# A change to a kernel

A Trainium2 kernel in raw Bass. Each change is traced through the code before it is run; then its result is given, and at the end why.

## The inputs

From the reference program:

~~~python
kernel_name = 'mk_vit_tower_cls_d2_tok_img1024_r4_776dd8'
~~~

The reference program's inputs, by name, type and shape:

~~~text
x: float32 [16, 3, 256, 256]
cls_tok: float32 [1, 1, 256]
L0_tok_learnable_weights: float32 [3]
L0_attn_Wq: float32 [256, 256]
L0_attn_Wk: float32 [256, 64]
L0_attn_Wv: float32 [256, 64]
L0_attn_Wo: float32 [256, 256]
L0_ffn_router_w: float32 [256, 4]
L0_ffn_router_b: float32 [4]
L0_ffn_w1: float32 [4, 256, 1024]
L0_ffn_w3: float32 [4, 256, 1024]
L0_ffn_w2: float32 [4, 1024, 256]
L1_attn_W_kqv: float32 [256, 768]
L1_attn_b_kqv: float32 [768]
L1_attn_W_proj: float32 [256, 256]
L1_attn_b_proj: float32 [256]
L1_attn_slopes: float32 [16]
L1_ffn_w_gate: float32 [1024, 256]
L1_ffn_w_up: float32 [1024, 256]
L1_ffn_w_down: float32 [256, 1024]
~~~

## The kernel

This version passes the check below. Parts that the changes do not touch are left out, as marked.

~~~python
import itertools
from contextlib import ExitStack
import numpy as np
import concourse.bass as bass
from concourse import mybir
ALU = mybir.AluOpType
ACT = mybir.ActivationFunctionType
AX = mybir.AxisListType
F32 = mybir.dt.float32
F16 = mybir.dt.float16
BF16 = mybir.dt.bfloat16
P = 128
B, CH, HW = 16, 3, 256
D = HW
NT = 2 * B + 1
CLS = 2 * B
NTOK = NT * P
PAD = 4
WP = HW + 2 * PAD
# ... lines 20 to 25 stand in the diff
        step(it * 2, 0, False)
        step(it * 2 + 1, 1, False)
    for n in range(2 * pairs, count):
        step(n, n % 2, n == count - 1)
class Scope:
    def __init__(self, nc, ctx, stage):
        self.nc, self.ctx, self.stage, self.sems = nc, ctx, stage, []
    def sb(self, name, shape, dt):
        return self.ctx.enter_context(self.nc.sbuf_tensor(f"{self.stage}_{name}", shape, dt))
    def ps(self, name, shape, dt=F32):
        return self.ctx.enter_context(self.nc.psum_tensor(f"{self.stage}_{name}", shape, dt))
    def sem(self, name):
        sem = self.ctx.enter_context(self.nc.semaphore(f"{self.stage}_{name}"))
        self.sems.append(sem)
        return sem
    def block(self):
        self.ctx.callback(self.clear)
        return self.ctx.enter_context(self.nc.Block())
    def clear(self):
        with self.nc.Block() as block:
            @block.sync
# ... lines 47 to 85 stand in the diff
        pads = s.sem("pads_zeroed")
        rows_zero = s.sem("expert_rows_zeroed")
# ... lines 88 to 350 stand in the diff
        self.MEAN = s.sb("MEAN", [P, NT], F32)
        self.DIFF = s.sb("DIFF", [P, NT], F32)
        self.VAR = s.sb("VAR", [P, NT], F32)
        self.STD = s.sb("STD", [P, NT], F32)
        self.RSTD = s.sb("RSTD", [P, NT], F32)
        self.stat = s.sem("stat_step")
        self.std = s.sem("std_ready")
    def vector(self, nc, dve):
        ST, MEAN, DIFF, VAR, stat = self.ST, self.MEAN, self.DIFF, self.VAR, self.stat
        nc.vector.tensor_tensor(MEAN[:], ST[:, :, 1], ST[:, :, 4], ALU.add)
        nc.vector.tensor_tensor(DIFF[:], ST[:, :, 1], ST[:, :, 4], ALU.subtract)
        nc.vector.tensor_tensor(VAR[:], ST[:, :, 2], ST[:, :, 5], ALU.add).then_inc(stat, 1)
# ... lines 363 to 369 left out
        nc.vector.reciprocal(self.RSTD[:], self.STD[:]).then_inc(stat, 1)
        dve.wait_ge(stat, 4)
    def scalar(self, nc, act):
        act.wait_ge(self.stat, 3)
        nc.scalar.activation(self.STD[:], self.VAR[:], ACT.Sqrt).then_inc(self.std, 1)
# ... lines 375 to 382 left out
KEY = HW
# ... lines 384 to 413 left out
        for bank in self.place[use]:
# ... lines 415 to 423 left out
def after(eng, sem, count):
    if not isinstance(count, int) or count > 0:
        eng.wait_ge(sem, count)
def image_steps(step, first=None):
# ... lines 428 to 433 left out
def attention(nc, stage, H, ST, w, wo, sel_q, sel_k, ident, blockdiag, stack_q, stack_k, rope=None, alibi=None):
# ... lines 435 to 449 left out
    with ExitStack() as ctx:
# ... lines 451 to 459 left out
        RAWO = s.sb("RAWO", [P, 2, D], F32)
        WH, WL = s.sb("WH", [P, 2, NCOL], F16), s.sb("WL", [P, 2, NCOL], F16)
        WOH, WOL = s.sb("WOH", [P, 2, D], F16), s.sb("WOL", [P, 2, D], F16)
        SELK = s.sb("SELK", [KR, 2, 4, P], F16)
# ... lines 464 to 467 left out
        MBD = s.sb("MBD", [P, NH, VW], F32)
# ... lines 469 to 511 left out
        consts = [(SELK[:], sel_k), (MBD[:], blockdiag), (RAWO[:], wo.rearrange("(k p) f -> p k f", p=P))]
# ... lines 513 to 540 left out
        c_in = s.sem("const_in")
# ... lines 542 to 623 left out
        def _(sp):
            for dst, src in firsts_:
                sp.dma_start(dst, src).then_inc(f_in, 16)
            for dst, src in consts:
                sp.dma_start(dst, src).then_inc(c_in, 16)
            if causal:
                sp.wait_ge(k_zero, 1)
                sp.wait_ge(bias_step, 6)
                for par in range(2):
                    for row, part in enumerate((AH, AL)):
                        a = 64 * par + 48 + row
                        sp.dma_start(AUG[a:a + 1, :, :], part[:, par, :]).then_inc(aug_in, 16)
# ... lines 636 to 639 left out
            def cls_values(m, par):
                after(sp, vbd, m - 1)
                sp.dma_start(VCB[:, par], VCD[m:m + 1, :].broadcast_to([P, NV])).then_inc(vcb[par], 16)
# ... lines 643 to 646 left out
            def query_stack(m, buf):
# ... lines 648 to 650 left out
                for src, blocks, ready in ((RH, (0, 1), rh), (RL, (2,), rl)):
                    sp.wait_ge(ready, m + 1)
                    for u in range(2):
                        rows = slice(64 * u, 64 * u + 64)
                        for b in blocks:
                            a = 64 * u + b * HD
                            if causal:
                                sp.dma_start(QS[a:a + HD, buf], src[rows]).then_inc(qs, 16)
# ... lines 659 to 672 left out
            def step(n):
                if alive(n):
                    max_rows(n, n % 3)
                if n == -2:
                    cls_values_out()
                if alive(n + 1):
                    cls_values(n + 1, (n + 1) % 2)
                if alive(n + 2):
                    query_stack(n + 2, (n + 2) % 3)
                    key_stack(n + 2, (n + 2) % 3)
            image_steps(step)
        @block.gpsimd
        def _(pool):
# ... lines 686 to 722 left out
            def add_bias(m):
# ... lines 724 to 726 left out
                two = slice(m * 2, m * 2 + 2)
# ... lines 728 to 758 left out
            def first(n):
# ... lines 760 to 786 left out
        def _(act):
# ... lines 788 to 858 left out
            def first(n):
# ... lines 860 to 920 left out
        def _(pe):
# ... lines 922 to 929 left out
            def weights(c, width):
# ... lines 931 to 1020 left out
            def half(h, rows):
# ... lines 1022 to 1243 left out
            def first(n):
# ... lines 1245 to 1254 left out
        def _(dve):
# ... lines 1256 to 1358 left out
            def score_max(m, u):
# ... lines 1360 to 1365 left out
                if causal and c == 0:
                    first, src = 4 * g, slot[:].rearrange("p a (h t) -> p a h t", t=P)
                else:
                    first, src = 2 * g, slot[:].rearrange("p a (h t) -> p a h t", t=KEY)
                out = MX[:, c].rearrange("p (u q) -> p u q", u=2)[:, :, first:first + (4 if causal and c == 0 else 2)]
                nc.vector.tensor_reduce(out, src, AX.X, ALU.max).then_inc(mx, 1)
            def part(a):
# ... lines 1373 to 1421 left out
            def add_out(m):
# ... lines 1423 to 1427 left out
                two = slice(m * 2, m * 2 + 2)
# ... lines 1429 to 1432 left out
            def first(n):
# ... lines 1434 to 1530 left out
def experts(nc, H, ST, XS, ident, router_w, router_b, w1, w3, w2, moe_sq, moe_rows):
    with ExitStack() as ctx:
# ... lines 1533 to 1560 left out
        M = s.sb("M", [P, NT, E4], F32)
        SUMS = s.sb("SUMS", [P, 2, 32 + NT, E4], F32)
# ... lines 1563 to 1578 left out
        c_in = s.sem("const_in")
# ... lines 1580 to 1616 left out
        def halves(m):
            e, kind = m // 3, m % 3
            return [a[:, e * 2048:(e + 1) * 2048] for a in ((W1H, W1L), (W3H, W3L), (W2H, W2L))[kind]]
# ... lines 1620 to 1640 left out
            def step(j, par):
                if not isinstance(j, int) or j + 2 < NBLK:
                    sp.wait_ge(xt, j + 1)
                    load(j + 2, par)
                if not isinstance(j, int) or j >= 1:
                    store(j - 1, 1 - par)
# ... lines 1647 to 1668 left out
        def _(act):
# ... lines 1670 to 1688 left out
            def high(j, par, fp):
                act.wait_ge(prod, j * 4 + fp + 1)
                if fp == 0 and (not isinstance(j, int) or j >= 2):
                    act.wait_ge(yf, j - 1)
                nc.scalar.activation(GH[:, par, 2 * fp:2 * fp + 2], GF[:, fp % 2].rearrange("p (f t) -> p f t", f=2), ACT.Copy).then_inc(gh, 1)
# ... lines 1694 to 1699 left out
            def step(j, par):
                silu(j, 0)
                if not isinstance(j, int) or j + 1 < NBLK:
                    x_high(j + 1, 1 - par)
                silu(j, 1)
                high(j, par, 0)
                silu(j, 2)
                high(j, par, 1)
                silu(j, 3)
                high(j, par, 2)
                if not isinstance(j, int) or j >= 1:
                    y_copy(j - 1, 1 - par)
                high(j, par, 3)
# ... lines 1713 to 1778 left out
            def step(j, par):
                e = expert(j)
                before = not isinstance(j, int) or j >= 1
                if before:
                    e1 = expert(j - 1)
                pe.wait_ge(xl, j + 1)
                up(j, par, 0, e)
                if not isinstance(j, int) or j + 1 < NBLK:
                    turn(j + 1, 1 - par)
                up(j, par, 1, e)
                if before:
                    down(j - 1, 1 - par, 0, e1)
                up(j, par, 2, e)
                if before:
                    down(j - 1, 1 - par, 1, e1)
                up(j, par, 3, e)
# ... lines 1795 to 1799 left out
        def _(dve):
# ... lines 1801 to 1867 left out
            dve.sem_inc(slots, 1)
# ... lines 1869 to 1872 left out
            dve.sem_inc(table, 1)
            for m in range(NM):
                hi, lo = halves(m)
                dve.wait_ge(wh, m + 1)
                nc.vector.scalar_tensor_tensor(out=lo, in0=RAW[:, m % 2], scalar=WS, in1=hi, op0=ALU.mult, op1=ALU.subtract).then_inc(wl, 1)
            def x_low(j, par):
                dve.wait_ge(xh, j + 1)
                nc.vector.tensor_tensor(XTL[:, par], PT[:], XTH[:, par], ALU.subtract).then_inc(xl, 1)
# ... lines 1881 to 1886 left out
            def low(j, par, fp):
                dve.wait_ge(gh, j * 4 + fp + 1)
                nc.vector.tensor_tensor(GL[:, par, 2 * fp:2 * fp + 2], GF[:, fp % 2].rearrange("p (f t) -> p f t", f=2), GH[:, par, 2 * fp:2 * fp + 2], ALU.subtract).then_inc(gl, 1)
            x_low(0, 0)
            def step(j, par):
                product(j, 0)
                if not isinstance(j, int) or j + 1 < NBLK:
                    x_low(j + 1, 1 - par)
                product(j, 1)
                low(j, par, 0)
                product(j, 2)
                low(j, par, 1)
                product(j, 3)
                low(j, par, 2)
                low(j, par, 3)
# ... lines 1902 to 1911 left out
def bit_ffn(nc, H, ST, wg, wu, wd, ident):
    with ExitStack() as ctx:
# ... lines 1914 to 1917 left out
        ONES = s.sb("ONES", [P, P], F32)
# ... lines 1919 to 1925 left out
        XS = s.sb("XS", [P, NT], F32)
# ... lines 1927 to 1949 left out
        wq = s.sem("weight_step")
# ... lines 1951 to 1982 left out
        def after(eng, sem, count):
            if not isinstance(count, int) or count > 0:
                eng.wait_ge(sem, count)
# ... lines 1986 to 1991 left out
        def _(pool):
            pool.memset(ONES[:], 1.0).then_inc(ones, 1)
# ... lines 1994 to 1997 left out
            def x_integers(t, par):
                pool.wait_ge(xr, t + 1)
                after(pool, xp, t - 1)
                pool.tensor_tensor(XI[:, par], XR[:, par], MAG[:].broadcast_to([P, D]), ALU.subtract).then_inc(xi, 1)
            def u_integers(t, par):
                pool.wait_ge(ur, t + 1)
                after(pool, up_, t - 1)
                pool.tensor_tensor(UI[:, par], UR[:, par], MAG[:].broadcast_to([P, F]), ALU.subtract).then_inc(ui, 1)
            def step(k, odd):
                if live(k - 1):
                    u_integers(k - 1, (odd + 1) % 2)
                if live(k + 2):
                    x_integers(k + 2, odd % 2)
# ... lines 2011 to 2014 left out
        def _(act):
            st.scalar(nc, act)
            for m in range(3):
# ... lines 2018 to 2020 left out
                nc.scalar.activation(UR[:].rearrange("p a f -> p (a f)"), RAW[:, m], ACT.Abs, accum_out=WSUM[:, m:m + 1]).then_inc(ws, 1)
            act.wait_ge(ws, 3)
            act.wait_ge(wq, 2)
            for m in range(3):
                nc.scalar.activation(RAW[:, m], RAW[:, m], ACT.Copy, scale=WINV[:, m:m + 1], bias=MAGIC).then_inc(wr, 1)
            def x_round(t, par):
                after(act, xi, t - 1)
                nc.scalar.activation(XR[:, par], XA[:, t], ACT.Copy, scale=XS[:, bass.ds(t, 1)], bias=MAGIC).then_inc(xr, 1)
            def turn_x(t, par):
                act.wait_ge(xp, t + 1)
                after(act, up, t - 1)
                nc.scalar.activation(XT[:, par], PX[:], ACT.Copy).then_inc(xt, 1)
            def step(k, odd):
                par, other = odd % 2, (odd + 1) % 2
                if live(k):
                    act.wait_ge(gate, k + 1)
                    after(act, u, k)
                    nc.scalar.activation(SG[:], PG[:].rearrange("p a f -> p (a f)"), ACT.Silu, scale=XG[:, 0, bass.ds(k, 1)]).then_inc(sg, 1)
                if live(k - 1):
                    act.wait_ge(q2, 5 * (k - 1) + 4)
                    after(act, ui, k - 2)
                    nc.scalar.activation(UR[:, other], U[:, other], ACT.Copy, scale=Q2[:, other, 3:4], bias=MAGIC).then_inc(ur, 1)
                if live(k - 2):
                    act.wait_ge(up_, k - 1)
                    after(act, yf, k - 3)
                    nc.scalar.activation(UT[:, par], PT[:], ACT.Copy).then_inc(ut, 1)
                if live(k + 1):
                    turn_x(k + 1, other)
                if live(k + 2):
                    x_round(k + 2, par)
# ... lines 2051 to 2056 left out
        def _(pe):
            pe.wait_ge(ones, 1)
            pe.wait_ge(ws, 3)
            nc.tensor.matmul(PM[:, 0:3], ONES[:], WSUM[:, 0:3], start=True, stop=True).then_inc(wtot, 1)
# ... lines 2061 to 2087 left out
            def step(k, odd):
                par, other = odd % 2, (odd + 1) % 2
                if live(k):
                    gate_up(k, par)
                if live(k - 3):
                    down(k - 3, other)
                if live(k - 2):
                    turn_u(k - 2, par)
                if live(k + 1):
                    turn_x(k + 1, other)
# ... lines 2098 to 2101 left out
        def _(dve):
# ... lines 2103 to 2118 left out
            nc.vector.tensor_reduce(XM[:], XA[:], AX.X, ALU.max, apply_absolute_value=True).then_inc(q1, 1)
# ... lines 2120 to 2122 left out
            nc.vector.reciprocal(XS[:], XM[:]).then_inc(q1, 1)
# ... lines 2124 to 2127 left out
            nc.vector.tensor_scalar(XS[:], XS[:], 127.0, None, ALU.mult).then_inc(q1, 1)
# ... lines 2129 to 2132 left out
            def product(t, par):
# ... lines 2134 to 2136 left out
                nc.vector.scalar_tensor_tensor(out=U[:, par], in0=PU[:].rearrange("p a f -> p (a f)"), scalar=XG[:, 1, bass.ds(t, 1)], in1=SG[:],
                                               op0=ALU.mult, op1=ALU.mult).then_inc(u, 1)
                dve.wait_ge(u, t + 1)
                nc.vector.tensor_reduce(Q2[:, par, 0:1], U[:, par], AX.X, ALU.max, apply_absolute_value=True).then_inc(q2, 1)
# ... lines 2141 to 2143 left out
                nc.vector.reciprocal(Q2[:, par, 2:3], Q2[:, par, 1:2]).then_inc(q2, 1)
                dve.wait_ge(q2, 5 * t + 3)
                nc.vector.tensor_scalar(Q2[:, par, 3:4], Q2[:, par, 2:3], 127.0, None, ALU.mult).then_inc(q2, 1)
                nc.vector.tensor_scalar(WORTH[:, bass.ds(t, 1)], Q2[:, par, 1:2], WMEAN[:, 2:3], None, ALU.mult).then_inc(q2, 1)
            def step(k, odd):
                if live(k):
                    product(k, odd % 2)
                if live(k - 3):
                    t = k - 3
                    dve.wait_ge(q2, 5 * t + 5)
# ... lines 2154 to 2166 stand in the diff
                  alibi=(slopes, positions, b_at1, b_cols, bo_at1, masks))
        bit_ffn(nc, H, ST, wg, wu, wd, ident)
        store(nc, H, out)
def store(nc, H, out):
    with ExitStack() as ctx:
        s = Scope(nc, ctx, "out")
        out_done = s.sem("out_done")
        block = s.block()
        @block.sync
        def _(sp):
            sp.dma_start(out[:, 0, :], H[0:B, CLS, :]).then_inc(out_done, 16)
# ... lines 2178 to 2190 stand in the diff
def rope_order():
    c, par, d, p = np.meshgrid(np.arange(2), np.arange(2), np.arange(HD // 2), np.arange(NPAIR), indexing="ij")
    return ((2 * p + par) * HD + 2 * d + c).reshape(-1)
def pair_rows():
# ... lines 2195 to 2203 stand in the diff
    def select(rows_in, high, low):
        m = np.zeros((rows_in, 2, 4, P), np.float16)
        for i in range(4):
            for par in range(2):
                for d in range(HD):
                    src = d * 4 + i if rows_in < P else par * 64 + d * 4 + i
                    for blk in high:
                        m[src, 0, i, 64 * par + blk * HD + d] = 1
                    for blk in low:
                        m[src, 1, i, 64 * par + blk * HD + d] = 1
        return m
    c["sel_q"] = np.zeros((P, 2, 2, NPAIR, P), np.float16)
    for half, par, d, p in itertools.product(range(2), range(2), range(HD // 2), range(NPAIR)):
        for a, blocks in enumerate(((0, 1), (2,))):
            for blk in blocks:
                c["sel_q"][par * 64 + d * 8 + p, a, half, p, 64 * par + blk * HD + 8 * half + d] = 1
    c["sel_k0"] = select(4 * HD, (0, 2), (1,))
    c["sel_k1"] = select(P, (0, 2), (1,))
# ... lines 2222 to 2235 left out
    for par in range(2):
# ... lines 2237 to 2267 left out
    vit_tower(nc, out=out, **aps)
    r = run_bass_kernel_spmd(nc, [arrays], core_ids=[0])
    return r.results[0]["out"]
~~~

## The check

Each version is built for the chip and then run in the instruction-level simulator with its race detector on. The run must end, and the outputs must be finite and agree with the reference within bounds. A version can fail by a data race, a semaphore race, a deadlock, NaN or inf, wrong values, a read of memory that it has not written, or a refusal by the build. The simulator fills memory that was never written with NaN and refuses most reads of bytes that still belong to an earlier tile. The race detector takes semaphore waits and drains, with what follows from them, as order. Queue order serves between TensorE's matmuls and transposes, except in the row-tile case below; on another engine it does not order a compute instruction's write after an earlier compute instruction's read, whatever the distance. It also counts as data races, when nothing orders them, two engines on one PSUM bank and 32-partition quadrant, reads included; two matmuls from different row tiles of one tiling mode into one bank and quadrant; and two Pool instructions in which different Q7 cores both read or both write the same 16 partitions, the cores being counted from each operand's start partition. A wait on an engine's compute instruction covers its earlier compute instructions. Most reads of SBUF or PSUM bytes last written under another tensor's name are refused, padding included.

## Change 1, to the kernel above

~~~diff
--- before.py
+++ after.py
@@ -20,6 +20,9 @@
 EPS = 1e-5
 STEPS = B
 CR = 16
+F_LAP, F_SEVEN, F_LEFT, F_RIGHT, F_DIFF2, F_ONE = 0, 1, 2, 4, 6, 7
+_DIFF, _SMOOTH = (1, 0, -1), (1, 2, 1)
+FILTERS = ((1, -4, 1), (1,) * 7, _SMOOTH, _DIFF, tuple(-t for t in _SMOOTH), _DIFF, tuple(2 * t for t in _DIFF), (1,))
 def run_steps(eng, step, count=STEPS):
     pairs = (count - 1) // 2
     with eng.Fori(0, pairs) as it:
@@ -47,39 +50,36 @@
             def _(sp):
                 for sem in self.sems:
                     sp.sem_clear(sem)
-def tokenizer(nc, H, ST, XS, x, cls_tok, learn, c16, cd, cw):
+def tokenizer(nc, H, ST, XS, x, cls_tok, learn, bands, less, cw):
     with ExitStack() as ctx:
         s = Scope(nc, ctx, "tok")
         X = s.sb("X", [P, B, CH, 2, HW], F32)
-        C16 = s.sb("C16", [P, 10, P], F16)
-        CD = s.sb("CD", [P, 6, P], F16)
+        BAND = s.sb("BAND", [P, 2, len(FILTERS), HW], F16)
+        LESS = s.sb("LESS", [P, P], F16)
         CW = s.sb("CW", [P, 2, HW], F32)
-        M = s.sb("M", [P, 6, 2, WP], F32)
+        M = s.sb("M", [P, 6, 2, HW], F32)
         MH = s.sb("MH", [P, 6, 2, WP], F16)
         ML = s.sb("ML", [P, 6, 2, WP], F16)
-        S1 = s.sb("S1", [P, 2, WP], F32)
-        U4 = s.sb("U4", [P, 2, WP], F32)
-        T3 = H[:, 24:28, :].rearrange("p (j c) w -> p j c w", c=2)
-        U7 = H[:, 28:32, :].rearrange("p (j c) w -> p j c w", c=2)
-        T3H, T3L, U7H, U7L = (H[:, 6 * i:6 * i + 6, :].bitcast(F16).rearrange("p j (c w) -> p j c w", c=2) for i in range(4))
-        GX2 = s.sb("GX2", [P, 2, 512], F32)
-        GY2 = s.sb("GY2", [P, 2, 512], F32)
-        DV = s.sb("DV", [P, 2, 2, HW], F32)
-        DW = s.sb("DW", [P, 2, 2, HW], F32)
+        VH = s.sb("VH", [P, 2, 2, HW], F16)
+        VL = s.sb("VL", [P, 2, 2, HW], F16)
+        G2 = s.sb("G2", [P, 2, 2, 2, HW], F32)
+        DW = s.sb("DW", [P, 512], F32)
         SUMS = s.sb("SUMS", [P, 3, 6], F32)
         SC1 = s.sb("SC1", [P, 4], F32)
         SC2 = s.sb("SC2", [P, 4], F32)
-        SCORE = s.sb("SCORE", [P, B * CH], F32)
+        SCORE = s.sb("SCORE", [P, 2, CH], F32)
         WT = s.sb("WT", [P, B, CH], F32)
-        TOT = s.sb("TOT", [P, B], F32)
-        RT = s.sb("RT", [P, B], F32)
+        TOT = s.sb("TOT", [P, 2], F32)
         LW = s.sb("LW", [P, CH], F32)
         LS = s.sb("LS", [P, 4], F32)
         LE = s.sb("LE", [P, CH], F32)
         ONES = s.sb("ONES", [P, P], F32)
         ZERO = s.sb("ZERO", [P, 2, D], F32)
         CLSROW = s.sb("CLSROW", [B, D], F32)
-        G = [[s.ps(f"{n}{k}", [P, 512]) for k in range(2)] for n in ("gx", "gy", "lp", "box")]
+        PB = s.ps("pb", [P, 2, 512])
+        PA = [s.ps(f"pa{q}", [P, 2, 512]) for q in range(2)]
+        PE_ = s.ps("pe", [P, 512])
+        PSC = s.ps("psc", [P, 512])
         x_in = [s.sem("x_in0"), s.sem("x_in1")]
         const_in = s.sem("const_in")
         small_in = s.sem("small_in")
@@ -88,263 +88,294 @@
         prob = s.sem("prob_ready")
         prob16 = s.sem("prob_rounded")
         split = s.sem("prob_split")
-        row2 = s.sem("row_pair_sum")
-        row3 = s.sem("row_121_sum")
-        row4 = s.sem("row_four_sum")
-        row6 = s.sem("row_six_sum")
-        row7 = s.sem("row_seven_sum")
-        t3h, t3l = s.sem("row_121_high"), s.sem("row_121_low")
-        u7h, u7l = s.sem("row_seven_high"), s.sem("row_seven_low")
-        full = [s.sem(f"{n}_full") for n in ("gx", "gy", "lp", "box")]
+        b_full = s.sem("laplace_and_rows_full")
+        a_full = s.sem("gradients_full")
+        e_full = s.sem("deviation_full")
+        v_hi, v_lo = s.sem("seven_high"), s.sem("seven_low")
+        lp_sum = s.sem("laplace_summed")
         sq = s.sem("squares_ready")
-        lp_sum = s.sem("laplace_summed")
         e2 = s.sem("edge_squared")
         edge = s.sem("edge_summed")
-        dev = s.sem("deviation_ready")
         devw = s.sem("deviation_weighted")
         var = s.sem("variance_summed")
-        comb = s.sem("score_step")
+        part = s.sem("score_part")
+        comb = s.sem("score_ready")
+        tot = s.sem("score_totals")
+        wstep = s.sem("weight_step")
+        weights = s.sem("weights_ready")
+        first_in = s.sem("first_channel_in")
+        mixed = s.sem("second_channel_in")
+        token = s.sem("tokens_ready")
+        learn_step = s.sem("learn_step")
         exps = s.sem("learn_exp")
-        wsm = s.sem("weight_step")
-        tot = s.sem("totals_ready")
-        fused = s.sem("fuse_step")
-        score_part = s.sem("score_part")
+        cls_zero = s.sem("cls_zeroed")
+        cls_row = s.sem("cls_row_in")
         block = s.block()
         x_v = x.rearrange("b s (c p) w -> b p s c w", p=P)
+        def image_loop(step):
+            for n in range(B):
+                step(n, n % 2, n == 0, n == B - 1)
         @block.sync
         def _(sp):
-            sp.dma_start(C16[:], c16).then_inc(const_in, 16)
-            sp.dma_start(CD[:], cd).then_inc(const_in, 16)
-            sp.dma_start(CW[:], cw).then_inc(const_in, 16)
-            sp.dma_start(CLSROW[:], cls_tok[0].broadcast_to([B, D])).then_inc(small_in, 16)
-            sp.dma_start(LW[:], learn.rearrange("(a c) -> a c", a=1).broadcast_to([P, CH])).then_inc(small_in, 16)
             def load(n, par):
                 for c in range(CH):
                     sp.dma_start(X[:, n, c], x_v[n, :, c]).then_inc(x_in[par], 16)
             load(0, 0)
+            sp.dma_start(BAND[:], bands).then_inc(const_in, 16)
+            sp.dma_start(LESS[:], less).then_inc(const_in, 16)
+            sp.dma_start(CW[:], cw).then_inc(const_in, 16)
             load(1, 1)
+            sp.dma_start(CLSROW[:], cls_tok[0].broadcast_to([B, D])).then_inc(small_in, 16)
+            sp.dma_start(LW[:], learn.rearrange("(a c) -> a c", a=1).broadcast_to([P, CH])).then_inc(small_in, 16)
             with sp.Fori(1, B // 2) as it:
                 for par in range(2):
                     sp.wait_ge(x_in[par], it * 16 * CH)
                     load(it * 2 + par, par)
-            sp.wait_ge(pads, 4)
+            sp.wait_ge(pads, 6)
             with sp.Fori(0, NBLK) as j:
                 sp.dma_start(XS[bass.ds(j * BS, BS), :].rearrange("(c p) d -> p c d", p=P), ZERO[:]).then_inc(rows_zero, 16)
             sp.wait_ge(rows_zero, 16 * NBLK)
         @block.gpsimd
         def _(pool):
-            pool.memset(M[:, :, :, 0:PAD], 0.0).then_inc(pads, 1)
-            pool.memset(M[:, :, :, PAD + HW:WP], 0.0).then_inc(pads, 1)
+            pool.sem_inc(split, CR)
+            for half in (MH, ML):
+                pool.memset(half[:, :, :, 0:PAD], 0.0).then_inc(pads, 1)
+                pool.memset(half[:, :, :, PAD + HW:WP], 0.0).then_inc(pads, 1)
             pool.memset(ONES[:], 1.0).then_inc(pads, 1)
             pool.memset(ZERO[:], 0.0).then_inc(pads, 1)
-            pool.wait_ge(pads, 4)
-            def front(k, j):
-                pool.wait_ge(prob, k + 1)
-                pool.wait_ge(row6, CR + k)
-                pool.tensor_tensor(S1[:, :, 0:WP - 1], M[:, j, :, 0:WP - 1], M[:, j, :, 1:WP], ALU.add).then_inc(row2, 1)
-                pool.wait_ge(row2, k + 1)
-                pool.tensor_tensor(U4[:, :, 0:WP - 3], S1[:, :, 0:WP - 3], S1[:, :, 2:WP - 1], ALU.add).then_inc(row4, 1)
-                pool.tensor_tensor(T3[:, j % 2], S1[:, :, PAD - 1:PAD + HW - 1], S1[:, :, PAD:PAD + HW], ALU.add).then_inc(row3, 1)
-            def low(k, j):
-                pool.wait_ge(t3h, k + 1)
-                pool.tensor_tensor(T3L[:, j], T3[:, j % 2], T3H[:, j], ALU.subtract).then_inc(t3l, 1)
-            def back(k, q):
-                pool.wait_ge(dev, CR + k + 1)
-                pool.wait_ge(var, CR + k - 1)
-                pool.tensor_tensor(DW[:, q], DV[:, q], CW[:], ALU.mult).then_inc(devw, 1)
-            pool.wait_ge(const_in, 48)
-            for c in range(CH):
-                front(c, c)
-                low(c, c)
-            def step(n, par, last):
+            def halves(n, par, first):
                 for c in range(CH):
-                    if not last:
-                        front(n * 3 + 3 + c, 3 * (1 - par) + c)
-                    back(n * 3 + c, (3 * par + c) % 2)
-                    if not last:
-                        low(n * 3 + 3 + c, 3 * (1 - par) + c)
-            run_steps(pool, step)
+                    k, j = n * 3 + c, 3 * par + c
+                    pool.wait_ge(prob, k + 1)
+                    if not first:
+                        pool.wait_ge(e_full, CR + k - 5)
+                    pool.tensor_copy(MH[:, j, :, PAD:PAD + HW], M[:, j]).then_inc(prob16, 1)
+                    pool.wait_ge(prob16, k + 1)
+                    pool.tensor_tensor(ML[:, j, :, PAD:PAD + HW], M[:, j], MH[:, j, :, PAD:PAD + HW], ALU.subtract).then_inc(split, 1)
+            halves(0, 0, True)
+            def step(n, par, first, last):
+                if not last:
+                    halves(n + 1, 1 - par, first)
+            image_loop(step)
         @block.scalar
         def _(act):
-            act.wait_ge(pads, 3)
-            def front(n, par):
+            act.sem_inc(edge, CR)
+            act.sem_inc(sq, CR)
+            act.sem_inc(v_hi, CR)
+            def sigmoids(n, par):
                 act.wait_ge(x_in[par], (n - par) * (8 * CH) + 16 * CH)
                 for c in range(CH):
                     k, j = n * 3 + c, 3 * par + c
-                    act.wait_ge(dev, CR + k - 5)
-                    nc.scalar.activation(M[:, j, :, PAD:PAD + HW], X[:, n, c], ACT.Sigmoid).then_inc(prob, 1)
+                    act.wait_ge(split, CR + k - 5)
+                    nc.scalar.activation(M[:, j], X[:, n, c], ACT.Sigmoid).then_inc(prob, 1)
             def high(k, j):
-                act.wait_ge(full[3], CR + k - 5)
-                act.wait_ge(row3, k + 1)
-                nc.scalar.activation(T3H[:, j], T3[:, j % 2], ACT.Copy).then_inc(t3h, 1)
-                act.wait_ge(row7, k + 1)
-                nc.scalar.activation(U7H[:, j], U7[:, j % 2], ACT.Copy).then_inc(u7h, 1)
-            def squares(k, q):
-                act.wait_ge(full[0], k + 1)
+                q = j % 2
+                act.wait_ge(b_full, k + 1)
+                act.wait_ge(e_full, CR + k - 1)
+                nc.scalar.activation(VH[:, q], PB[:, :, HW:512], ACT.Copy).then_inc(v_hi, 1)
+            def squares(k, j):
+                q = j % 2
+                act.wait_ge(a_full, k + 1)
                 act.wait_ge(edge, CR + k - 1)
-                nc.scalar.activation(GX2[:, q], G[0][q][:], ACT.Square)
-                act.wait_ge(full[1], k + 1)
-                nc.scalar.activation(GY2[:, q], G[1][q][:], ACT.Square).then_inc(sq, 1)
-            def root(k, q, jj):
+                nc.scalar.activation(G2[:, q], PA[q][:].rearrange("p w (f h) -> p w f h", f=2), ACT.Square).then_inc(sq, 1)
+            def root(k, j):
+                q = j % 2
                 act.wait_ge(e2, k + 1)
-                nc.scalar.activation(GY2[:, q], GX2[:, q], ACT.Sqrt, accum_out=SUMS[:, 0, jj:jj + 1]).then_inc(edge, 1)
-            act.sem_inc(edge, CR)
-            act.sem_inc(sq, CR)
-            front(0, 0)
-            for c in range(CH):
-                high(c, c)
-            def step(n, par, last):
-                if not last:
-                    front(n + 1, 1 - par)
+                nc.scalar.activation(G2[:, q, :, 1], G2[:, q, :, 0], ACT.Sqrt, accum_out=SUMS[:, 0, j:j + 1]).then_inc(edge, 1)
+            sigmoids(0, 0)
+            high(0, 0)
+            def scale_first(n):
+                act.wait_ge(weights, n + 1)
+                nc.scalar.activation(H[:, bass.ds(n * 2, 2), :], X[:, n, 0], ACT.Copy, scale=WT[:, n, 0:1]).then_inc(first_in, 1)
+            def step(n, par, first, last):
                 for c in range(CH):
                     k, j = n * 3 + c, 3 * par + c
+                    squares(k, j)
+                    if not (last and c == 2):
+                        high(k + 1, (j + 1) % 6)
                     if c == 0:
                         act.wait_ge(comb, CR + n - 1)
-                    squares(k, j % 2)
-                    if not last:
-                        high(k + 3, (j + 3) % 6)
-                    if c:
-                        root(k - 1, (j - 1) % 2, j - 1)
-                root(n * 3 + 2, (3 * par + 2) % 2, 3 * par + 2)
-            run_steps(act, step)
-            act.wait_ge(wsm, 1)
-            nc.scalar.activation(LE[:], LW[:], ACT.Exp, bias=LS[:, 0:1], accum_out=LS[:, 1:2]).then_inc(exps, 1)
-            act.wait_ge(fused, 3)
-            with act.Fori(0, B) as n:
-                nc.scalar.activation(H[:, bass.ds(n * 2, 2), :], X[:, n, 0], ACT.Copy, scale=WT[:, n, 0:1]).then_inc(fused, 1)
+                    root(k, j)
+                    if c == 0 and not last:
+                        sigmoids(n + 1, 1 - par)
+                    if c == 2 and not first:
+                        scale_first(n - 1)
+                if first:
+                    act.wait_ge(learn_step, 1)
+                    nc.scalar.activation(LE[:], LW[:], ACT.Exp, bias=LS[:, 0:1], accum_out=LS[:, 1:2]).then_inc(exps, 1)
+            image_loop(step)
+            scale_first(B - 1)
         @block.tensor
         def _(pe):
-            pe.sem_inc(full[3], CR)
+            pe.sem_inc(e_full, CR)
             pe.wait_ge(const_in, 48)
-            def band(out, q, k0, src, first, last, consts):
-                same, to0, to1 = k0, k0 + 1, k0 + 2
-                nc.tensor.matmul(out[q][:], consts[:, same], src(slice(0, 2)), start=first, stop=False, skip_group_check=True)
-                nc.tensor.matmul(out[q][:, 0:HW], consts[:, to0], src(1), start=False, stop=False, skip_group_check=True)
-                return nc.tensor.matmul(out[q][:, HW:512], consts[:, to1], src(0), start=False, stop=last, skip_group_check=True)
-            def step(n, par, last):
+            pe.wait_ge(pads, 6)
+            chunks = [(half, kc) for half in (MH, ML) for kc in range(2)]
+            window = (slice(0, P + 3), slice(P - 3, HW))
+            def laplace_rows(k, j):
+                pe.wait_ge(split, CR + k + 1)
+                pe.wait_ge(v_lo, CR + k)
+                pe.wait_ge(lp_sum, CR + k)
+                for w in range(2):
+                    out = PB[:, w].rearrange("p (f h) -> p f h", f=2)
+                    for i, (half, kc) in enumerate(chunks):
+                        a = PAD + w * P
+                        cols = slice(0, HW) if i == 0 else window[kc]
+                        nc.tensor.matmul(out[:, :, cols], half[:, j, kc, a:a + P], BAND[:, kc, F_LAP:F_LAP + 2, cols],
+                                         start=i == 0, stop=False, skip_group_check=True)
+                    for shift in (-1, 1):
+                        for half, kc in chunks:
+                            a = PAD + w * P + shift
+                            own = slice(kc * P, kc * P + P)
+                            mm = nc.tensor.matmul(out[:, 0, own], half[:, j, kc, a:a + P], BAND[:, kc, F_ONE, own],
+                                                  start=False, stop=shift == 1 and half is ML and kc == 1, skip_group_check=True)
+                mm.then_inc(b_full, 1)
+            def gradients(k, j):
+                q = j % 2
+                pe.wait_ge(sq, CR + k - 1)
+                for w in range(2):
+                    out = PA[q][:, w].rearrange("p (f h) -> p f h", f=2)
+                    for shift, f in ((-1, F_LEFT), (1, F_RIGHT)):
+                        for i, (half, kc) in enumerate(chunks):
+                            a = PAD + w * P + shift
+                            opens = shift == -1 and i == 0
+                            cols = slice(0, HW) if opens else window[kc]
+                            nc.tensor.matmul(out[:, :, cols], half[:, j, kc, a:a + P], BAND[:, kc, f:f + 2, cols],
+                                             start=opens, stop=False, skip_group_check=True)
+                    for i, (half, kc) in enumerate(chunks):
+                        a = PAD + w * P
+                        mm = nc.tensor.matmul(out[:, 1, window[kc]], half[:, j, kc, a:a + P], BAND[:, kc, F_DIFF2, window[kc]],
+                                              start=False, stop=i == 3, skip_group_check=True)
+                mm.then_inc(a_full, 1)
+            def deviation(k, j):
+                q = j % 2
+                pe.wait_ge(v_lo, CR + k + 1)
+                pe.wait_ge(var, CR + k)
+                for i, half in enumerate((MH, ML)):
+                    nc.tensor.matmul(PE_[:], LESS[:], half[:, j, :, PAD:PAD + HW], start=i == 0, stop=False, skip_group_check=True)
+                for hc in range(2):
+                    for half in (VH, VL):
+                        for wc in range(2):
+                            cols = window[wc]
+                            mm = nc.tensor.matmul(PE_[:, hc * HW + cols.start:hc * HW + cols.stop], half[:, q, wc, hc * P:hc * P + P],
+                                                  BAND[:, wc, F_SEVEN, cols], start=False, stop=half is VL and wc == 1, skip_group_check=True)
+                mm.then_inc(e_full, 1)
+            def total(n, par):
+                pe.wait_ge(comb, CR + n + 1)
+                pe.wait_ge(weights, n)
+                nc.tensor.matmul(PSC[:, 0:CH], ONES[:], SCORE[:, par], start=True, stop=True).then_inc(tot, 1)
+            laplace_rows(0, 0)
+            gradients(0, 0)
+            def step(n, par, first, last):
                 for c in range(CH):
                     k, j = n * 3 + c, 3 * par + c
-                    q = j % 2
-                    pe.wait_ge(split, k + 1)
-                    pe.wait_ge(sq, CR + k - 1)
-                    for i, (half, k0, sh) in enumerate(((MH, 0, 1), (ML, 0, 1), (MH, 3, -1), (ML, 3, -1))):
-                        a = PAD + sh
-                        mm = band(G[0], q, k0, lambda r: half[:, j, r, a:a + HW], i == 0, i == 3, C16)
-                    mm.then_inc(full[0], 1)
-                    pe.wait_ge(lp_sum, CR + k - 1)
-                    for i, half in enumerate((MH, ML)):
-                        band(G[2], q, 6, lambda r: half[:, j, r, PAD:PAD + HW], i == 0, False, C16)
-                        for a in (PAD - 1, PAD + 1):
-                            mm = nc.tensor.matmul(G[2][q][:], C16[:, 9], half[:, j, :, a:a + HW], start=False,
-                                                  stop=(i == 1 and a > PAD), skip_group_check=True)
-                    mm.then_inc(full[2], 1)
-                    pe.wait_ge(t3l, k + 1)
-                    for i, half in enumerate((T3H, T3L)):
-                        mm = band(G[1], q, 0, lambda r: half[:, j, r, :], i == 0, i == 1, CD)
-                    mm.then_inc(full[1], 1)
-                    pe.wait_ge(u7l, k + 1)
-                    pe.wait_ge(dev, CR + k - 1)
-                    for i, half in enumerate((U7H, U7L)):
-                        mm = band(G[3], q, 3, lambda r: half[:, j, r, :], i == 0, i == 1, CD)
-                    mm.then_inc(full[3], 1)
-            run_steps(pe, step)
-            pe.wait_ge(comb, CR + STEPS)
-            nc.tensor.matmul(G[0][0][:, 0:B * CH], ONES[:], SCORE[:], start=True, stop=True).then_inc(tot, 1)
+                    more = not (last and c == 2)
+                    if more:
+                        laplace_rows(k + 1, (j + 1) % 6)
+                    deviation(k, j)
+                    if c == 1 and not first:
+                        total(n - 1, 1 - par)
+                    if more:
+                        gradients(k + 1, (j + 1) % 6)
+            image_loop(step)
+            total(B - 1, 1)
         @block.vector
         def _(dve):
-            for ahead in (row6, dev, var, lp_sum, comb):
+            for ahead in (v_lo, lp_sum, var, comb):
                 dve.sem_inc(ahead, CR)
-            dve.wait_ge(pads, 3)
-            def front(k, j):
-                dve.wait_ge(prob, k + 1)
-                dve.wait_ge(full[3], CR + k - 5)
-                nc.vector.tensor_copy(MH[:, j], M[:, j]).then_inc(prob16, 1)
-                dve.wait_ge(prob16, k + 1)
-                nc.vector.tensor_tensor(ML[:, j], M[:, j], MH[:, j], ALU.subtract).then_inc(split, 1)
-            def seven(k, j):
-                dve.wait_ge(row3, k + 1)
-                dve.wait_ge(row4, k + 1)
-                nc.vector.tensor_tensor(U7[:, j % 2], U4[:, :, PAD - 3:PAD - 3 + HW], S1[:, :, PAD + 1:PAD + 1 + HW], ALU.add).then_inc(row6, 1)
-                dve.wait_ge(row6, CR + k + 1)
-                nc.vector.tensor_tensor(U7[:, j % 2], U7[:, j % 2], M[:, j, :, PAD + 3:PAD + 3 + HW], ALU.add).then_inc(row7, 1)
+            dve.wait_ge(const_in, 48)
+            nc.vector.memset(H[:, CLS, :], 0.0).then_inc(cls_zero, 1)
+            dve.wait_ge(small_in, 32)
+            dve.wait_ge(cls_zero, 1)
+            nc.vector.tensor_copy(H[0:B, CLS, :], CLSROW[:]).then_inc(cls_row, 1)
+            nc.vector.tensor_reduce(LS[:, 0:1], LW[:], AX.X, ALU.max, negate=True).then_inc(learn_step, 1)
+            dve.wait_ge(cls_row, 1)
+            nc.vector.bn_stats(ST[:, CLS, :], H[:, CLS, :])
+            def laplace(k, j):
+                dve.wait_ge(v_hi, CR + k + 1)
+                nc.vector.tensor_reduce(SUMS[:, 1, j:j + 1], PB[:, :, 0:HW], AX.XY, ALU.add, apply_absolute_value=True).then_inc(lp_sum, 1)
             def low(k, j):
-                dve.wait_ge(u7h, k + 1)
-                nc.vector.tensor_tensor(U7L[:, j], U7[:, j % 2], U7H[:, j], ALU.subtract).then_inc(u7l, 1)
-            def back(k, j):
+                q = j % 2
+                dve.wait_ge(v_hi, CR + k + 1)
+                nc.vector.tensor_tensor(VL[:, q], PB[:, :, HW:512], VH[:, q], ALU.subtract).then_inc(v_lo, 1)
+            def edge_square(k, j):
                 q = j % 2
                 dve.wait_ge(sq, CR + k + 1)
-                nc.vector.tensor_tensor(GX2[:, q], GX2[:, q], GY2[:, q], ALU.add).then_inc(e2, 1)
-                dve.wait_ge(full[2], k + 1)
-                nc.vector.tensor_reduce(SUMS[:, 1, j:j + 1], G[2][q][:], AX.X, ALU.add, apply_absolute_value=True).then_inc(lp_sum, 1)
-                dve.wait_ge(full[3], CR + k + 1)
-                dve.wait_ge(var, CR + k - 1)
-                nc.vector.scalar_tensor_tensor(out=DV[:, q], in0=G[3][q][:].rearrange("p (c w) -> p c w", c=2), scalar=-1.0 / 49.0,
-                                               in1=M[:, j, :, PAD:PAD + HW], op0=ALU.mult, op1=ALU.add).then_inc(dev, 1)
-            def finish(k, j):
-                q = j % 2
+                nc.vector.tensor_tensor(G2[:, q, :, 0], G2[:, q, :, 0], G2[:, q, :, 1], ALU.add).then_inc(e2, 1)
+            def variance(k, j):
+                dve.wait_ge(e_full, CR + k + 1)
+                dve.wait_ge(var, CR + k)
+                nc.vector.scalar_tensor_tensor(out=DW[:], in0=PE_[:], scalar=1.0 / 2401.0, in1=CW[:].rearrange("p c w -> p (c w)"),
+                                               op0=ALU.mult, op1=ALU.mult).then_inc(devw, 1)
                 dve.wait_ge(devw, k + 1)
-                nc.vector.tensor_tensor_reduce(out=DW[:, q], in0=DW[:, q], in1=DV[:, q], scale=1.0, scalar=0.0,
+                nc.vector.tensor_tensor_reduce(out=DW[:], in0=DW[:], in1=PE_[:], scale=1.0, scalar=0.0,
                                                op0=ALU.mult, op1=ALU.add, accum_out=SUMS[:, 2, j:j + 1]).then_inc(var, 1)
-            for c in range(CH):
-                front(c, c)
-                seven(c, c)
-                low(c, c)
-            def step(n, par, last):
+            def combine(n, par):
+                dve.wait_ge(edge, CR + n * 3 + 3)
+                dve.wait_ge(var, CR + n * 3 + 3)
+                dve.wait_ge(lp_sum, CR + n * 3 + 3)
+                a = slice(3 * par, 3 * par + 3)
+                nc.vector.tensor_scalar(SC1[:, 0:3], SUMS[:, 2, a], 0.58, None, ALU.mult).then_inc(part, 1)
+                dve.wait_ge(part, n * 2 + 1)
+                nc.vector.scalar_tensor_tensor(out=SC2[:, 0:3], in0=SUMS[:, 1, a], scalar=0.21, in1=SC1[:, 0:3],
+                                               op0=ALU.mult, op1=ALU.add).then_inc(part, 1)
+                dve.wait_ge(part, n * 2 + 2)
+                nc.vector.scalar_tensor_tensor(out=SCORE[:, par], in0=SUMS[:, 0, a], scalar=0.42, in1=SC2[:, 0:3],
+                                               op0=ALU.mult, op1=ALU.add).then_inc(comb, 1)
+            def weigh(n):
+                dve.wait_ge(tot, n + 1)
+                nc.vector.tensor_reduce(TOT[:, 0:1], PSC[:, 0:CH], AX.X, ALU.add).then_inc(wstep, 1)
+                dve.wait_ge(wstep, n * 3 + 1)
+                nc.vector.tensor_scalar(TOT[:, 0:1], TOT[:, 0:1], 2.0, 2e-6, ALU.mult, ALU.add).then_inc(wstep, 1)
+                dve.wait_ge(wstep, n * 3 + 2)
+                nc.vector.reciprocal(TOT[:, 1:2], TOT[:, 0:1]).then_inc(wstep, 1)
+                dve.wait_ge(wstep, n * 3 + 3)
+                nc.vector.scalar_tensor_tensor(out=WT[:, n], in0=PSC[:, 0:CH], scalar=TOT[:, 1:2], in1=LE[:],
+                                               op0=ALU.mult, op1=ALU.add).then_inc(weights, 1)
+            def mix(n, c):
+                two = bass.ds(n * 2, 2)
+                if c == 1:
+                    dve.wait_ge(first_in, n + 1)
+                else:
+                    dve.wait_ge(mixed, n + 1)
+                nc.vector.scalar_tensor_tensor(out=H[:, two, :], in0=X[:, n, c], scalar=WT[:, n, c:c + 1],
+                                               in1=H[:, two, :], op0=ALU.mult, op1=ALU.add).then_inc(mixed if c == 1 else token, 1)
+            def stats(n):
+                dve.wait_ge(token, n + 1)
+                for c in range(2):
+                    nc.vector.bn_stats(ST[:, n * 2 + c, :], H[:, n * 2 + c, :])
+            laplace(0, 0)
+            low(0, 0)
+            def step(n, par, first, last):
                 for c in range(CH):
                     k, j = n * 3 + c, 3 * par + c
-                    if not last:
-                        front(k + 3, 3 * (1 - par) + c)
-                    back(k, j)
-                    if not last:
-                        seven(k + 3, 3 * (1 - par) + c)
-                    finish(k, j)
-                    if not last:
-                        low(k + 3, 3 * (1 - par) + c)
-                dve.wait_ge(edge, CR + n * 3 + 3)
-                dve.wait_ge(var, CR + n * 3 + 3)
-                a = slice(3 * par, 3 * par + 3)
-                nc.vector.tensor_scalar(SC1[:, 0:3], SUMS[:, 2, a], 0.58, None, ALU.mult).then_inc(score_part, 1)
-                dve.wait_ge(score_part, n * 2 + 1)
-                nc.vector.scalar_tensor_tensor(out=SC2[:, 0:3], in0=SUMS[:, 1, a], scalar=0.21, in1=SC1[:, 0:3],
-                                               op0=ALU.mult, op1=ALU.add).then_inc(score_part, 1)
-                dve.wait_ge(score_part, n * 2 + 2)
-                nc.vector.scalar_tensor_tensor(out=SCORE[:, bass.ds(n * 3, 3)], in0=SUMS[:, 0, a], scalar=0.42, in1=SC2[:, 0:3],
-                                               op0=ALU.mult, op1=ALU.add).then_inc(comb, 1)
-            run_steps(dve, step)
-            dve.wait_ge(small_in, 32)
-            nc.vector.tensor_reduce(LS[:, 0:1], LW[:], AX.X, ALU.max, negate=True).then_inc(wsm, 1)
-            dve.wait_ge(exps, 1)
-            nc.vector.reciprocal(LS[:, 2:3], LS[:, 1:2]).then_inc(wsm, 1)
-            dve.wait_ge(wsm, 2)
-            nc.vector.tensor_scalar(LE[:], LE[:], LS[:, 2:3], 0.5, ALU.mult, ALU.mult).then_inc(wsm, 1)
-            dve.wait_ge(tot, 1)
-            score = G[0][0][:, 0:B * CH].rearrange("p (b c) -> p b c", c=CH)
-            nc.vector.tensor_reduce(TOT[:], score, AX.X, ALU.add).then_inc(wsm, 1)
-            dve.wait_ge(wsm, 4)
-            nc.vector.tensor_scalar(TOT[:], TOT[:], 1e-6, None, ALU.add).then_inc(wsm, 1)
-            dve.wait_ge(wsm, 5)
-            nc.vector.reciprocal(RT[:], TOT[:]).then_inc(wsm, 1)
-            dve.wait_ge(wsm, 6)
-            nc.vector.scalar_tensor_tensor(out=WT[:], in0=score, scalar=0.5, in1=RT[:].rearrange("p (b a) -> p b a", a=1).broadcast_to([P, B, CH]),
-                                           op0=ALU.mult, op1=ALU.mult).then_inc(fused, 1)
-            dve.wait_ge(fused, 1)
-            nc.vector.tensor_tensor(WT[:], WT[:], LE[:].rearrange("p (a c) -> p a c", a=1).broadcast_to([P, B, CH]), ALU.add).then_inc(fused, 1)
-            nc.vector.memset(H[:, CLS, :], 0.0).then_inc(fused, 1)
-            dve.wait_ge(fused, 3)
-            nc.vector.tensor_copy(H[0:B, CLS, :], CLSROW[:])
-            with dve.Fori(0, B // 2) as it:
-                pair = [it * 2, it * 2 + 1]
-                for c in (1, 2):
-                    for u, n in enumerate(pair):
-                        dve.wait_ge(fused, n + 4) if c == 1 else dve.wait_ge(wsm, it * 4 + u + 7)
-                        two = bass.ds(n * 2, 2)
-                        nc.vector.scalar_tensor_tensor(out=H[:, two, :], in0=X[:, n, c], scalar=WT[:, n, c:c + 1],
-                                                       in1=H[:, two, :], op0=ALU.mult, op1=ALU.add).then_inc(wsm, 1)
-                for u, n in enumerate(pair):
-                    dve.wait_ge(wsm, it * 4 + u + 9)
-                    for c in range(2):
-                        nc.vector.bn_stats(ST[:, n * 2 + c, :], H[:, n * 2 + c, :])
-            nc.vector.bn_stats(ST[:, CLS, :], H[:, CLS, :])
+                    edge_square(k, j)
+                    if not (last and c == 2):
+                        laplace(k + 1, (j + 1) % 6)
+                        low(k + 1, (j + 1) % 6)
+                    variance(k, j)
+                    if first:
+                        continue
+                    if c == 0:
+                        combine(n - 1, 1 - par)
+                    if c == 1:
+                        weigh(n - 1)
+                    if c == 2:
+                        mix(n - 1, 1)
+                        mix(n - 1, 2)
+                        stats(n - 1)
+                if first:
+                    dve.wait_ge(exps, 1)
+                    nc.vector.reciprocal(LS[:, 2:3], LS[:, 1:2]).then_inc(learn_step, 1)
+                    dve.wait_ge(learn_step, 2)
+                    nc.vector.tensor_scalar(LE[:], LE[:], LS[:, 2:3], 0.5, ALU.mult, ALU.mult).then_inc(learn_step, 1)
+                    dve.wait_ge(learn_step, 3)
+            image_loop(step)
+            combine(B - 1, 1)
+            weigh(B - 1)
+            mix(B - 1, 1)
+            mix(B - 1, 2)
+            stats(B - 1)
 class Stats:
     def __init__(self, s, ST):
         self.ST = ST
@@ -2154,13 +2185,13 @@
                     dve.wait_ge(yf, t + 1)
                     nc.vector.scalar_tensor_tensor(out=H[:, t, :], in0=PY[:, 0:D], scalar=WORTH[:, bass.ds(t, 1)], in1=H[:, t, :], op0=ALU.mult, op1=ALU.add).then_inc(yd, 1)
             slots(step)(dve)
-def vit_tower(nc, x, cls_tok, learn, c16, cd, cw, w_at0, wo_at0, sel_q, sel_k0, sel_k1, blockdiag, stack_q0, stack_q1, stack_k, trig_q, trig_k,
+def vit_tower(nc, x, cls_tok, learn, bands, less, cw, w_at0, wo_at0, sel_q, sel_k0, sel_k1, blockdiag, stack_q0, stack_q1, stack_k, trig_q, trig_k,
               w_at1, b_at1, b_cols, wo_at1, bo_at1, slopes, positions, masks, ident, router_w, router_b, w1, w3, w2, wg, wu, wd, moe_sq, moe_rows, out):
     with ExitStack() as ctx:
         H = ctx.enter_context(nc.sbuf_tensor("H", [P, NT, D], F32))
         ST = ctx.enter_context(nc.sbuf_tensor("ST", [P, NT, 6], F32))
         XS = nc.dram_tensor("moe_xs", (ROWS, D), F32).ap()
-        tokenizer(nc, H, ST, XS, x, cls_tok, learn, c16, cd, cw)
+        tokenizer(nc, H, ST, XS, x, cls_tok, learn, bands, less, cw)
         attention(nc, "at0", H, ST, w_at0, wo_at0, sel_q, sel_k0, ident, blockdiag, stack_q0, stack_k, rope=(trig_q, trig_k))
         experts(nc, H, ST, XS, ident, router_w, router_b, w1, w3, w2, moe_sq, moe_rows)
         attention(nc, "at1", H, ST, w_at1, wo_at1, sel_q, sel_k1, ident, blockdiag, stack_q1, stack_k,
@@ -2178,13 +2209,13 @@
             with sp.Fori(0, B) as b:
                 sp.dma_start(out[b, 1:HW + 1, :].rearrange("(c p) d -> p c d", p=P), H[:, bass.ds(b * 2, 2), :]).then_inc(out_done, 16)
             sp.wait_ge(out_done, 16 * (B + 1))
-def band(lo, hi, taps):
-    full = np.zeros((2 * P, 2 * P), np.float32)
-    for o in range(2 * P):
-        for i, t in zip(range(lo, hi + 1), taps):
-            if 0 <= o + i < 2 * P:
+def band(taps):
+    full, reach = np.zeros((HW, HW), np.float32), len(taps) // 2
+    for o in range(HW):
+        for i, t in zip(range(-reach, reach + 1), taps):
+            if 0 <= o + i < HW:
                 full[o + i, o] = t
-    return [full[:P, :P], full[P:, :P], full[:P, P:]]
+    return full
 def head_order():
     a, par, d, i = np.meshgrid(np.arange(2), np.arange(2), np.arange(HD), np.arange(4), indexing="ij")
     return ((2 * (2 * i + a) + par) * HD + d).reshape(-1)
@@ -2195,9 +2226,8 @@
     return np.concatenate([np.arange(0, HD, 2), np.arange(1, HD, 2)])
 def shape_constants():
     c = {}
-    smooth = band(-1, 1, (1, 2, 1))
-    c["c16"] = np.stack(smooth + [-m for m in smooth] + band(-1, 1, (1, -4, 1)) + [np.eye(P)], 1).astype(np.float16)
-    c["cd"] = np.stack(band(-1, 1, (1, 0, -1)) + band(-3, 3, (1,) * 7), 1).astype(np.float16)
+    c["bands"] = np.stack([band(taps) for taps in FILTERS], 1).reshape(2, P, len(FILTERS), HW).transpose(1, 0, 2, 3).astype(np.float16)
+    c["less"] = (-49 * np.eye(P)).astype(np.float16)
     n = np.array([min(i + 3, HW - 1) - max(i - 3, 0) + 1 for i in range(HW)], np.float32)
     c["cw"] = (n[:, None] * n[None, :] / 49.0).astype(np.float32).reshape(2, P, HW).transpose(1, 0, 2).copy()
     c["ident"] = np.eye(P, dtype=np.float32)
~~~

### Trace

1. Hunks in order.
 - Constants: `FILTERS`, eight tap sets, and the indices F_LAP to F_ONE.
 - Buffers: BAND, LESS, VH, VL, G2 and a flat DW arrive. M loses its padding and the H aliases go. PSUM becomes `PB` (2 banks), `PA` (2×2), `PE_` (1) and `PSC` (1).
 - Semaphores: b_full, a_full, e_full, v_hi, v_lo and the weight chain.
 - SP reorders its loads and waits `pads` 6. Pool does the f16 split.
 - ACT does sigmoid, high half, squares, root and first-channel scale. PE does banded matmuls with the image half as stationary operand.
 - DVE does reductions, the weights per image, mixing and stats.
 - `vit_tower` arguments and the host constants `bands` and `less`.

2. Space. PSUM: 2+4+1+1 = 8 banks, exactly the eight of the Trainium skill's PSUM page. SBUF per partition: H 33792, ST 792, X 98304, BAND 8192, LESS 256, CW 2048, M 12288, MH and ML 12672, VH and VL 4096, G2 8192, DW 2048, ONES 512, ZERO 2048, CLSROW 1024, and a few hundred bytes of small tiles. The total is about 186700, well below 208 KiB.

3. Host bands. `np.stack(...,1)` gives [256, 8, 256]; reshape and transpose give [128, 2, 8, 256], matching BAND. `full[o + i, o] = t` puts the input row first, so it is a contraction operand. For kc=0 the rows 0..127 reach outputs up to 130, and `slice(0, P + 3)` ends at 131. For kc=1 the outputs begin at 125, and `slice(P - 3, HW)` starts there. No tap is cut.

4. Arithmetic of the matmuls. `half[:, j, kc, a:a + P]` is [h, w], so the output is [w, h].
 - PB: field 0 is the vertical (1,-4,1) plus two identity terms at w±1, the Laplacian. Field 1 is the vertical seven-sum.
 - PA: field 0 is smooth(left) minus smooth(right). Field 1 is diff(left)+diff(right)+2·diff(centre). Both are Sobel up to a sign, which the squares remove.
 - Deviation: VH[w, h] against F_SEVEN returns [h, w], and LESS adds -49·m. So PE_ = -49·(m - box/49), and the factor 1/2401 restores the square. CW has the same [h, (hc w)] layout.
 - Column reach: w=1, shift=1 ends at 4+128+1+128 = 261, inside 264.
 The values agree with the removed code.

5. Are columns accumulated before they are opened? In each group the first matmul has `cols = slice(0, HW)` over both fields, 512 columns of one bank, with start. PE_ opens with 512 columns also. Later matmuls use start=False in the same bank, and each w has its own bank. The mid-group stop at hc=0 is harmless here: every matmul of the group has skip_group_check=True, and the skill says `last_mm` has no observable effect on hardware.

6. PB handshakes. `laplace_rows(k)` waits v_lo and lp_sum at CR+k, so low(k-1) and laplace(k-1) have read. `high(k)` waits b_full k+1. DVE waits `v_hi, CR + k + 1`, so ACT has left both banks before DVE reads. ACT returns only at b_full k+2, which needs both DVE reads. No two engines meet on PB.

7. PA, PE_ and PSC. `gradients(k)` waits sq CR+k-1, so squares(k-2) has left the same q. `deviation(k)` waits var CR+k, after the second PE_ read of k-1. `total(n)` waits weights n, after the last PSC read of n-1. Each DVE instruction takes at most one PSUM tensor: PE_ with CW, DW with PE_, PB with VH, PSC with LE. Pool touches SBUF only.

8. Ring reuse.
 - M: ACT waits split CR+k-5, made by the subtract of k-6.
 - MH/ML: Pool waits e_full CR+k-5 for k≥6. deviation(k-6) follows gradients(k-6) on PE. For k=3..5 slots 3..5 are fresh, so `first` is right.
 - VH: high waits e_full CR+k-1, deviation(k-2); the DVE read of k-2 is covered through b_full. VL: low follows v_hi, so it inherits that wait.
 - G2: squares waits edge CR+k-1, root(k-2), which itself waited e2. All closed.

9. Same-engine DVE hazards, where queue order does not order a write after a read.
 - SC1: its read increments `part`, waited before stmt 3.
 - SC2: its read increments comb; PE total waits comb, and weigh waits tot before the next combine.
 - TOT[:,1:2]: read by the weights instruction; total(n+1) waits weights n+1, and DVE then waits tot n+2.
 - DW: `var, CR + k` before rewriting.
 - SCORE[par]: weigh(n-1) waited tot before combine(n).
 - SUMS row 1: laplace(6) in step 1, c=2 follows combine(0) in c=0, whose stmt 2 was waited. SUMS row 0: ACT waits comb CR+n-1, that is combine(n-2).

10. First trips. PE lap(0) needs split 17, v_lo 16 and lp_sum 16. b_full 1 releases high(0), v_hi 17, then laplace(0) and low(0). gradients(0) needs sq 15; squares(0), edge_square(0). lap(1) needs v_lo 17; high(1) needs e_full 16, the initial value; dev(0) needs v_lo 17. root(0) needs e2 1, then sigmoids(1) run before lap(3) needs split 20. At the end of step 0 ACT needs learn_step 1, issued by DVE at its start, and DVE then needs exps 1. No cycle.

11. Middle trip n. DVE c=0: combine(n-1) needs edge, var and lp_sum at CR+3n, all from step n-1. PE c=1: total(n-1) after dev(3n+1). DVE c=1: weigh(n-1) after variance(3n+1). ACT c=2: scale_first(n-1) after root(3n+2), which needs edge_square(3n+2), placed after weigh. mix(n-1,1), mix(n-1,2) and stats(n-1) come last on DVE, after scale_first. Pool halves(n+1) needs e_full at most CR+3n, dev(3n-1), from the previous trip. No cycle.

12. Last trip. n=15, c=2 skips lap, high and gradients. Then combine(15), total(15, par 1) with comb CR+16 and weights 15, weigh, scale_first with weights 16, and mix with first_in 16. The counts meet.

13. Prologue and memory. pads: four in the loop plus ONES and ZERO, 6. Memsets cover columns 0..3 and 260..263 and the split covers the rest. CLSROW and LW are waited by small_in 32. The CLS rows are zeroed, waited, copied, waited, then measured. LE is final at learn_step 3 before any weigh. X reaches mix through ACT's x_in wait and first_in. Every pre-increment is on the engine that later increments that semaphore.

14. Shapes less certain: `AX.XY` over [P,2,256] into [P,1], and a Sqrt with `accum_out` over a strided [P,2,256]. The skill's accumulator adds along the free dim, and both free dims belong to one partition. The weights formula 1/(2·tot+2e-6) equals 0.5/(tot+1e-6).

15. Weighing. No fault was found. The riskiest access is the sharing of PB by PE, ACT and DVE, closed by `dve.wait_ge(v_hi, CR + k + 1)` together with PE's waits on v_lo and lp_sum. A smaller doubt remains over the multi-dimensional reductions. The forecast is a pass.

Verdict before the run: it passes the check (chance of passing: 83 in 100).

### Result

The version passed the check. It also gave the right result on a Trainium2 chip.

## Why change 1 passed

A near version failed with a data race:

~~~text
PsumBankConflict: PSUM bank conflict (core 0): Activation READ(tok_pb) and the earlier DVE READ(tok_pb) both use PSUM bank 0, partitions 0-31, and nothing orders them: the earlier instruction is DVE instruction #5 and engine Activation is only synchronized with DVE instructions through #0.
Prior Instruction I-1397 : DVE TensorReduce wait:S[tok_laplace_and_rows_full]>=1 out=[dt.float32@tok_SUMS_set+6:[[18, 128], [1, 1]]] in=[dt.float32@tok_pb_set:[[1024, 128], [512, 2], [1, 256]]] op=AluOpType.add axis=AxisListType.XY apply_absolute_value=True  update:S[tok_laplace_summed]++1
[cut]
~~~

From that version to this one:

~~~diff
--- before.py
+++ after.py
@@ -113,10 +113,7 @@
         block = s.block()
         x_v = x.rearrange("b s (c p) w -> b p s c w", p=P)
-        def image_loop(eng, step):
-            step(0, 0, True, False)
-            with eng.Fori(0, B // 2 - 1) as it:
-                step(it * 2 + 1, 1, False, False)
-                step(it * 2 + 2, 0, False, False)
-            step(B - 1, 1, False, True)
+        def image_loop(step):
+            for n in range(B):
+                step(n, n % 2, n == 0, n == B - 1)
         @block.sync
         def _(sp):
@@ -160,5 +157,5 @@
                 if not last:
                     halves(n + 1, 1 - par, first)
-            image_loop(pool, step)
+            image_loop(step)
         @block.scalar
         def _(act):
@@ -207,5 +204,5 @@
                     act.wait_ge(learn_step, 1)
                     nc.scalar.activation(LE[:], LW[:], ACT.Exp, bias=LS[:, 0:1], accum_out=LS[:, 1:2]).then_inc(exps, 1)
-            image_loop(act, step)
+            image_loop(step)
             scale_first(B - 1)
         @block.tensor
@@ -281,5 +278,5 @@
                     if more:
                         gradients(k + 1, (j + 1) % 6)
-            image_loop(pe, step)
+            image_loop(step)
             total(B - 1, 1)
         @block.vector
@@ -296,5 +293,5 @@
             nc.vector.bn_stats(ST[:, CLS, :], H[:, CLS, :])
             def laplace(k, j):
-                dve.wait_ge(b_full, k + 1)
+                dve.wait_ge(v_hi, CR + k + 1)
                 nc.vector.tensor_reduce(SUMS[:, 1, j:j + 1], PB[:, :, 0:HW], AX.XY, ALU.add, apply_absolute_value=True).then_inc(lp_sum, 1)
             def low(k, j):
@@ -374,5 +371,5 @@
                     nc.vector.tensor_scalar(LE[:], LE[:], LS[:, 2:3], 0.5, ALU.mult, ALU.mult).then_inc(learn_step, 1)
                     dve.wait_ge(learn_step, 3)
-            image_loop(dve, step)
+            image_loop(step)
             combine(B - 1, 1)
             weigh(B - 1)
~~~

The risky place is `PB`: both of its banks are written by TensorE, read by ScalarE in `high` (`PB[:, :, HW:512]`), and read by VectorE in `laplace` and `low`. The Laplacian columns and the seven-sum columns are disjoint, yet they share banks and partitions, and the check counts two engines on one bank and quadrant as a race, reads included. The Trainium skill's PSUM page says the same of the chip: ScalarE-read with VectorE-read raises the collision even at disjoint columns.

The line that keeps it right is `dve.wait_ge(v_hi, CR + k + 1)` in `laplace`. ScalarE starts `v_hi` at CR, so that count means `high(k)` has finished reading. VectorE then reads, and ScalarE returns only at `b_full` k+2, which TensorE reaches after waiting `v_lo` and `lp_sum` at CR+k+1.

The near version waited `dve.wait_ge(b_full, k + 1)` there. `high(k)` waits the same count, so both readers were released together. The message shows it: the prior TensorReduce carries `wait:S[tok_laplace_and_rows_full]>=1`, and the Activation read of `tok_pb` in bank 0 is synchronized with VectorE only through #0. The Activation is likely `high(0, 0)`. The change from `Fori` to an unrolled loop does not bear on this pair.

The trace in hindsight. The forecast was right, and step 6 decided it: it names the `v_hi` wait, which the near version's `laplace` lacked, and the return path through `b_full` k+2.

Step 8 explains the skipped Pool wait only for k=3..5; `halves(0, 0, True)` also skips it for k=0..2, harmlessly, since those slots are fresh too.

The pass settles step 14's doubt over `AX.XY` and the strided Sqrt with `accum_out`: both build and give right values, and the chip run was right too. No step rested on left-out lines.

To carry over. When two engines read different columns of one PSUM bank after the same matmul, check that one reader waits on the other's completion and not merely on the matmul's semaphore.
